# Gated graph network with GRU updates, grouped convolutions and layer normalisation

A Trainium2 kernel in raw Bass, and a series of changes to it. Each change is traced through the code, then its result is given.

The kernel runs 80 steps listed in `GRAPH`; each step applies one of five gated layers to one of 16 graphs. TensorE aggregates messages and forms the gate products in PSUM, ScalarE computes the sigmoids and the tanh and writes the high fp16 halves, VectorE computes `candidate` and `new_state`, and GpSimd computes the kept share and the low halves of `state_lo` and `natural_lo`. The sync queue transposes states between `HT` and the two slots of `NAT`. Finished graphs are turned back, masked, added to the input and normalised, and the first 32 nodes of graphs 0 to 11 feed a batched group convolution in the stages of `BATCH_AT`. Every hand-over between engines is a semaphore wait on a counted increment.

## The inputs

The reference program's inputs, by name, type and shape:

~~~text
x: float32 [16, 512, 128]
adj: float32 [16, 512, 512]
nodemask: float32 [16, 512]
L0_gnn_weight: float32 [5, 128, 128]
L0_gnn_w_ih: float32 [384, 128]
L0_gnn_w_hh: float32 [384, 128]
L0_gnn_b_ih: float32 [384]
L0_gnn_b_hh: float32 [384]
L1_gnn_W1: float32 [5, 128, 256]
L1_gnn_b1: float32 [5, 256]
L1_gnn_W2: float32 [5, 256, 128]
L1_gnn_b2: float32 [5, 128]
L1_gnn_fusion_w: float32 [5]
~~~

## The kernel

This version passes the check below. Parts that the changes do not touch are left out, as marked.

~~~python
from contextlib import ExitStack
from math import e as EULER
import concourse.bass as bass
from concourse import mybir
ALU = mybir.AluOpType
ACT = mybir.ActivationFunctionType
AX_X = mybir.AxisListType.X
F32 = mybir.dt.float32
F16 = mybir.dt.float16
F8 = mybir.dt.float8e4
U32 = mybir.dt.uint32
P = 128
B, N, D = 16, 512, 128
L = 5
NI = N // P
K = B * L
GROUPS = [list(range(25)), [0, 1, 2, 3, 4, 5, 6, 7, 8], [0, 9, 10, 11, 12, 13, 14],
          [6, 7, 8, 12, 13, 14], [3, 4, 5, 9, 10, 11]]
G = len(GROUPS)
HID = 256
NH = HID // P
Q = 4
S = P // Q
NC = B // Q
EPS = 1e-5
WARM_UP = 6
WSCALE = 1024.0
UNSCALE = 1.0 / WSCALE
ROUNDS = [(0, 1, 2, 3),
          (0, 1, 2, 3, 4, 5),
          (0, 1, 2, 3, 5, 4, 6),
          (0, 1, 5, 2, 6, 3, 7, 4),
          (0, 5, 1, 6, 2, 7, 3, 8, 4),
          (6, 7, 9, 4, 5, 8),
          (6, 10, 7, 8, 9),
          (11, 10, 7, 8, 9),
          (11, 10, 12, 8, 9),
          (11, 10, 13, 9),
          (11, 10, 14, 15),
          (11, 12, 13, 14, 15),
          (12, 13, 14, 15),
          (12, 13, 14, 15),
          (12, 13, 14, 15)]
GRAPH = [g for turn in ROUNDS for g in turn]
LAYER = [GRAPH[:t].count(g) for t, g in enumerate(GRAPH)]
STEP_OF = {(g, l): t for t, (g, l) in enumerate(zip(GRAPH, LAYER))}
FIRST = [STEP_OF[b, 0] for b in range(B)]
FINAL = [STEP_OF[b, L - 1] for b in range(B)]
PREV = [STEP_OF[g, l - 1] if l else None for g, l in zip(GRAPH, LAYER)]
BY_DMA = E0 = 12
SPLIT = [l < L - 1 or g < BY_DMA for g, l in zip(GRAPH, LAYER)]
KEPT = [sum(SPLIT[:t + 1]) for t in range(K)]
TURNED = [3 if b < BY_DMA else 1 for b in range(B)]
SCALED = [t + (3 if b < BY_DMA else 2) for b, t in enumerate(TURNED)]
NEW_LAYER = [LAYER.index(l) for l in range(L)]
assert len(GRAPH) == K and FIRST == sorted(FIRST) and FINAL == sorted(FINAL)
assert all(t - p >= 4 for t, p in enumerate(PREV) if p is not None)
CAST_AT = {4: 5, 5: 6, 6: 11, 7: 15, 8: 19, 9: 23, 10: 27, 11: 36, 12: 46, 13: 49, 14: 51, 15: 53}
LOAD_A_AT = {4: 3, 5: 4, 6: 8, 7: 12, 8: 16, 9: 20, 10: 24, 11: 31, 12: 39, 13: 43, 14: 47, 15: 50}
LOAD_X_AT = {4: 2, 5: 3, 6: 9, 7: 15, 8: 25, 9: 28, 10: 34, 11: 37, 12: 44, 13: 46, 14: 48, 15: 51}
assert all(k > CAST_AT.get(b - 3, 0) + 1 for b, k in LOAD_A_AT.items())
assert all(k > FIRST[b - 3] - 3 for b, k in LOAD_X_AT.items())
assert all(FIRST[b] >= k + 3 for b, k in CAST_AT.items())
TAIL = NC - 1
SLOT = [Q * sum(len(m) for m in GROUPS[1:g]) for g in range(1, G + 1)]
PACK = SLOT[-1]
WIDE = P + PACK
BATCH_AT = {"prep": (62, 0), "A01": (64, 0), "A2": (71, 1), "B0": (72, 0), "B1": (72, 1), "S": (73, 0),
            "T": (73, 1), "D": (74, 0), "sum": (75, 0)}
BATCH_MM = {n: i + 1 for i, n in enumerate(("selt", "bdd", "A01", "A2", "B0a", "B0b", "B1a", "B1b", "Sa", "Sb",
                                            "Ta", "Tb", "Da", "Db", "sum"))}
BATCH_EA = {n: i + 1 for i, n in enumerate(("selt", "A01", "A2", "B0a", "B0b", "B1a", "B1b", "Sa", "Sb",
                                            "Ta", "Tb", "Db"))}
BATCH_GP = {n: i + 1 for i, n in enumerate(("zero", "sel", "ge", "le", "br", "bda", "row"))}
EARLY = K - 2
assert E0 == Q * TAIL
COLS_OF = [slice(S if t >= K - Q else 0, N) for t in range(K)]
ROWS_OF = [S if max(m) >= S // 2 else S // 2 for m in GROUPS]
BIAS_ROW = len(GROUPS[0])
assert BIAS_ROW < S
assert ROWS_OF == [S] + [S // 2] * (G - 1)
COL = [sum(Q * r for r in ROWS_OF[:g]) for g in range(G + 1)]
def batch_stage(k, half):
    for name, at in BATCH_AT.items():
        if at == (k, half):
            return name
    return None
# ... lines 88 to 95 left out
def graph_net_kernel(nc, x, adj, nodemask, weight, w_ih, w_hh, b_ih, b_hh, W1, b1, W2, b2, fusion_w, out):
    ctx = ExitStack()
    with ctx:
        def sb(name, shape, dt):
            return ctx.enter_context(nc.sbuf_tensor(name, shape, dt))
        def pb(name, shape):
            return ctx.enter_context(nc.psum_tensor(name, shape, F32))
        def sem(name):
            return ctx.enter_context(nc.semaphore(name))
        A8 = sb("A8", [P, B, NI, N], F8)
        HT = sb("HT", [P, B, 2, N], F16)
        H = sb("H", [P, B, N], F32)
        AS = sb("AS", [P, 3, NI, N], F32)
        XS = sb("XS", [P, 3, NI, D], F32)
        XR = sb("XR", [P, 3, NI, D], F32)
        NAT = sb("NAT", [P, 2, 2, NI, D], F16)
        AG = sb("AG", [P, 2, 2, N], F16)
        Y = sb("Y", [P, 4, NI, D], F32)
        YM = sb("YM", [P, NI, D], F32)
        R = sb("R", [P, N], F32)
        Z = sb("Z", [P, N], F32)
        T = sb("T", [P, N], F32)
        ZH = sb("ZH", [P, N], F32)
        WC = sb("WC", [P, L, 2, 3, D], F16)
        WH = sb("WH", [P, 2, 3, D], F16)
        BRZ = sb("BRZ", [P, 2], F32)
        BHN = sb("BHN", [P, 1], F32)
        IDF = sb("IDF", [P, P], F32)
        I32 = sb("I32", [P, S], F32)
        rows_m, rows_i, rows_h, rows_1 = 0, B * NI, B * NI + 3, B * NI + 6
        ROWS = sb("ROWS", [rows_1 + G * NH, P], F32)
        COLS = sb("COLS", [P, rows_1 + G * NH], F32)
        MASK = COLS[:, 0:rows_i].rearrange("p (b i) -> p b i", b=B)
        BI = COLS[:, rows_i:rows_h]
        BH = COLS[:, rows_h:rows_1]
        B1 = COLS[:, rows_1:].rearrange("p (g j) -> p g j", g=G)
        ST = sb("ST", [P, NI, 6], F32)
        ZST = sb("ZST", [P, 6], F32)
        ZSTB = sb("ZSTB", [P, TAIL, 6], F32)
        MV = sb("MV", [P, 4 + NC, NI, 2], F32)
        VE = sb("VE", [P, 4 + NC, NI + 1], F32)
        RS = sb("RS", [P, 4 + NC, NI + 1], F32)
        NB = sb("NB", [P, 4, NI + 1], F32)
        NHALF = sb("NHALF", [P, G * NC], F32)
        ONE = sb("ONE", [P, 2], F32)
        BD = sb("BD", [P, G, NC, Q, S], F32)
        X1 = sb("X1", [P, NC, D], F32)
        CM = sb("CM", [P, G, S], F32)
        CMT = sb("CMT", [P, G, S], F32)
        FW = sb("FW", [P, G], F32)
        FX = sb("FX", [P, G], F32)
        EC = sb("EC", [P, G], F32)
        FS = sb("FS", [P, 4], F32)
        MS = sb("MS", [P, G], F32)
        DEG = sb("DEG", [P, 3, G * NC], F32)
        DG = [DEG[:, i, :] for i in range(3)]
# ... lines 152 to 154 left out
        YT = sb("YT", [P, COL[G]], F32)
        H1 = sb("H1", [P, NH, G, P], F32)
        S2 = sb("S2", [P, G, D], F32)
        ZO = sb("ZO", [P, D], F32)
        scr = BD[:, :, :, :, :].rearrange("p g c q s -> p (g c q s)")
        WI = scr[:, 0:3 * D].rearrange("p (g e) -> p g e", g=3)
        WHS = scr[:, 3 * D:6 * D].rearrange("p (g e) -> p g e", g=3)
        WL = scr[:, 6 * D:11 * D].rearrange("p (l e) -> p l e", l=L)
        WT = scr[:, 11 * D:15 * D]
        WIT = WT[:, 0:3 * D]
        WLT = scr[:, 14 * D:19 * D].rearrange("p (l e) -> p l e", l=L)
        y_flat = Y[:, :, :, :].rearrange("p s i d -> p (s i d)")
        y_end = G * NC * S
        AM = y_flat[:, 0:y_end].rearrange("p (g c m) -> p g c m", g=G, c=NC)
        AT = y_flat[:, y_end:2 * y_end].rearrange("p (g c m) -> p g c m", g=G, c=NC)
        AB = y_flat[:, 2 * y_end:2 * y_end + NC * S].rearrange("p (c m) -> p c m", c=NC)
        AMF = y_flat[:, 0:y_end].rearrange("p (x m) -> p x m", m=S)
        def y_halves(b):
            return Y[:, b % 4, :, :].rearrange("p i d -> p (i d)").bitcast(F16)\
                .rearrange("p (h i d) -> p h i d", h=2, i=NI)
# ... lines 175 to 182 left out
        XE = as_flat[:, 0:D]
        RE = as_flat[:, D:2 * D]
        ZE = as_flat[:, 2 * D:3 * D]
        TE = as_flat[:, 3 * D:4 * D]
        ZHE = as_flat[:, 4 * D:5 * D]
        HE = as_flat[:, 5 * D:6 * D]
        YE = pA2[:, 0, 0:P]
        AGE = as_flat[:, 7 * D:8 * D].bitcast(F16).rearrange("p (h q n) -> p h q n", h=2, q=Q)
        HP = as_flat[:, 8 * D:9 * D].rearrange("p (q n) -> p q n", q=Q)
        ME = ONE[:, 1:2]
        def as_part(at, n):
            return as_flat[:, 9 * D + at:9 * D + at + n]
        YTB = as_part(0, TAIL * WIDE).rearrange("p (c x) -> p c x", c=TAIL)
        H1B = as_part(720, NH * TAIL * WIDE).rearrange("p (h c x) -> p h c x", h=NH, c=TAIL)
        STB = as_part(2160, TAIL * 2 * P).rearrange("p (c x) -> p c x", c=TAIL)
        S2B = as_part(2928, TAIL * 2 * D).rearrange("p (c j e) -> p c j e", c=TAIL, j=2)
        FUB = as_part(3696, TAIL * D).rearrange("p (c e) -> p c e", c=TAIL)
        BDD = as_part(4080, TAIL * P).rearrange("p (c x) -> p c x", c=TAIL)
        SELT = as_part(4464, P)
        BDA = as_part(2928, TAIL * WIDE).rearrange("p (c x) -> p c x", c=TAIL)
        SEL = as_part(720, P)
        GM = as_part(848, PACK)
        BR = as_part(976, PACK)
        RDB = as_part(0, TAIL * D)
        def packed(t, g):
            return t[:, :, SLOT[g - 1]:SLOT[g]]
        pRE, pZE = [pC[:, i * P:(i + 1) * P] for i in range(2)]
        pHNE, pINE = [pA2[:, 0, i * P:(i + 1) * P] for i in range(2)]
        LAST_BANKS = [pA2[:, 1, :], pC, pA2[:, 0, :], pC, pA2[:, 1, :], pR, pZ]
        LAST_PARTS = [slice(0, 3), slice(3, G)]
        FUT = pF[:, 0:D]
        BACK_BANKS = [pF] * (B - 1) + [pHN]
        AGC = pC[:, 0:S]
        ld_x = [sem(f"ld_x{i}") for i in range(3)]
        ld_xr = [sem(f"ld_xr{i}") for i in range(3)]
        ld_a = [sem(f"ld_a{i}") for i in range(3)]
# ... lines 219 to 252 left out
        BD_STEPS = 4 + Q
# ... lines 254 to 325 left out
        def _(sp):
            def load_x(b):
                if b >= 3:
                    sp.wait_ge(nat_lo, b - 2)
                    sp.wait_ge(x_t, b - 2)
                sp.dma_start(XS[:, b % 3, :, :], x[b, :, :].rearrange("(i p) d -> p i d", p=P)).then_inc(ld_x[b % 3], 16)
            def load_a(b):
                sp.dma_start(AS[:, b % 3, :, :], adj[b, :, :].rearrange("(i p) n -> p i n", p=P)).then_inc(ld_a[b % 3], 16)
            def transpose(t):
                b = GRAPH[t]
                if LAYER[t] == 0:
                    sp.wait_ge(nat_lo, b + 1)
                    sp.dma_start_transpose(HT[:, b, :, :].rearrange("p h (i n) -> p (h i) n", i=NI),
                                           NAT[:, t % 2, :, :, :].rearrange("p h i d -> p (h i d)"))\
                        .then_inc(turn[t % 2], 16)
                else:
                    sp.wait_ge(ag_mm, t - 1)
                    if LAYER[t - 2] == 0 and t >= 4:
                        sp.wait_ge(turn[t % 2], 16 * ((t - 2) // 2))
                    sp.wait_ge(h_lo, KEPT[PREV[t]])
                    sp.dma_start_transpose(NAT[:, t % 2, :, :, :].rearrange("p h i d -> p (h i) d"),
                                           HT[:, b, :, :].rearrange("p h n -> p (h n)"))\
                        .then_inc(turn[t % 2], 16)
            def turn_back(b):
                sp.wait_ge(h_lo, KEPT[FINAL[b]])
                if b < 4:
                    sp.wait_ge(bd_p, BD_STEPS - 1)
# ... lines 353 to 365 left out
            def store_z(c):
                sp.wait_ge(g_zo, 1)
                sp.dma_start(out[Q * c:Q * c + Q, 0:S, :], FUB[:, c, :]).then_inc(st_z, 16)
# ... lines 369 to 374 left out
            load_x(1)
            load_a(1)
            load_x(2)
            load_a(2)
            load_x(3)
            sp.dma_start(WL[:, 1:L, :], weight[1:L, :, :].rearrange("l d e -> d l e")).then_inc(ld_wl, 16)
            for t in range(2, K):
                transpose(t)
                for b in range(BY_DMA):
                    if t == FINAL[b] + 4:
                        turn_back(b)
                for b in range(B):
                    if t == FINAL[b] + SCALED[b] + 5:
# ... lines 388 to 399 left out
        def _(pool):
# ... lines 401 to 414 left out
            def natural_lo(t):
                b = GRAPH[t]
                pool.wait_ge(nat_hi, b + 1)
                g_.tensor_tensor(NAT[:, t % 2, 1, :, :], XS[:, b % 3, :, :], NAT[:, t % 2, 0, :, :],
                                 ALU.subtract).then_inc(nat_lo, 1)
            def first_state(t):
                b = GRAPH[t]
                if t < 2:
                    pool.wait_ge(x_hi, t + 1)
                    pool.wait_ge(x_lo, t + 1)
                else:
                    pool.wait_ge(turn[t % 2], 16 * (t // 2))
                g_.tensor_tensor(H[:, b, :], HT[:, b, 0, :], HT[:, b, 1, :], ALU.add).then_inc(hm, 1)
            def kept_share(k):
                b = GRAPH[k]
                if LAYER[k] == 0:
                    pool.wait_ge(hm, b + 1)
                if k > 0:
                    pool.wait_ge(h_v, k)
                pool.wait_ge(sig_z, k + 1)
                cs = COLS_OF[k]
                g_.tensor_tensor(ZH[:, cs], Z[:, cs], H[:, b, cs], ALU.mult).then_inc(zh_p, 1)
            def halves(b):
                if b > 0:
                    pool.wait_ge(f_y, b)
                pool.wait_ge(back_t[b % 2], 16 * (b // 2 + 1))
                g_.tensor_tensor(YM[:, :, :], y_halves(b)[:, 0], y_halves(b)[:, 1], ALU.add).then_inc(f_sum, 1)
            def state_lo(k):
                b = GRAPH[k]
                pool.wait_ge(h_hi, KEPT[k])
                g_.tensor_tensor(HT[:, b, 1, :], H[:, b, :], HT[:, b, 0, :], ALU.subtract).then_inc(h_lo, 1)
            def residual(b):
                pool.wait_ge(f_ym, b + 1)
                if b >= 4:
                    pool.wait_ge(st_y[b % 4], 32 * (b // 4))
                pool.wait_ge(ld_xr[b % 3], 16 * (b // 3 + 1))
                g_.tensor_tensor(Y[:, b % 4, :, :], YM[:, :, :], XR[:, b % 3, :, :], ALU.add).then_inc(f_y, 1)
            def inverse_root(b):
                w = b % 4
                if b >= 4:
                    pool.wait_ge(f_on, b - 3)
                if b < E0:
                    pool.wait_ge(f_mv, b + 1)
                    g_.tensor_scalar(VE[:, w, 0:NI], MV[:, w, :, 1], 1.0 + EPS, EPS * EPS, ALU.mult, ALU.add)
                    g_.tensor_scalar(VE[:, w, NI:NI + 1], MV[:, w, 0:1, 1], EPS, None, ALU.add).then_inc(f_sc, 1)
                    pool.wait_ge(f_sc, 3 * b + 1)
                    g_.tensor_tensor(RS[:, w, :], VE[:, w, :], NHALF[:, 0:NI + 1], ALU.pow).then_inc(f_sc, 1)
                    pool.wait_ge(f_sc, 3 * b + 2)
                    g_.tensor_tensor(VE[:, w, 0:NI], MV[:, w, :, 0], RS[:, w, 0:NI], ALU.mult)
                    g_.tensor_tensor(VE[:, w, NI:NI + 1], MV[:, w, 0:1, 0], RS[:, w, NI:NI + 1], ALU.mult).then_inc(f_sc, 1)
                    pool.wait_ge(f_sc, 3 * b + 3)
                    g_.tensor_scalar(NB[:, w, :], VE[:, w, :], -1.0, None, ALU.mult).then_inc(f_nb, 1)
                    return
                pool.wait_ge(f_var, b - E0 + 1)
                g_.tensor_tensor(RS[:, w, :], VE[:, w, :], NHALF[:, 0:NI + 1], ALU.pow).then_inc(f_rs, 1)
            def inverse_root_z():
                pool.wait_ge(z_v, 3)
                g_.tensor_tensor(RS[:, 4 + TAIL, 0:1], VE[:, 4 + TAIL, 0:1], NHALF[:, 0:1], ALU.pow).then_inc(z_p, 1)
            def inverse_roots_batch():
                pool.wait_ge(g_z, 3)
                g_.tensor_tensor(RS[:, 4:4 + TAIL, 0], VE[:, 4:4 + TAIL, 0], NHALF[:, 0:TAIL], ALU.pow).then_inc(g_rs, 1)
            def prepare_batch(k):
                at = [sum(len(m) for m in GROUPS[1:g]) for g in range(1, G + 1)]
# ... lines 478 to 496 left out
                elif 59 <= k < 61:
# ... lines 498 to 503 left out
                    if g == G - 1:
                        last.then_inc(g_gp, 1)
                        pool.wait_ge(g_gp, BATCH_GP["bda"])
                        rows = BD[:, 0, 0:TAIL, :, 0:len(GROUPS[0])].rearrange("p c q n -> p (c q) n")
                        g_.tensor_scalar(rows, rows, IDF[:, BIAS_ROW:BIAS_ROW + 1], None, ALU.add).then_inc(g_gp, 1)
                elif k == 57:
                    for g in range(1, G):
# ... lines 511 to 536 left out
            def early_root():
                pool.wait_ge(e_var, 3)
                g_.tensor_tensor(RS[:, 4 + TAIL, 1:2], VE[:, 4 + TAIL, 1:2], NHALF[:, 0:1], ALU.pow).then_inc(e_rs, 1)
            def normalise(b, blocks):
                w = b % 4
                pool.wait_ge(f_nb, b + 1)
                for i in blocks:
                    last = g_.tensor_scalar(Y[:, w, i, :], Y[:, w, i, :], MV[:, w, i, 0:1], RS[:, w, i:i + 1],
                                            ALU.subtract, ALU.mult)
                last.then_inc(f_dn, 1)
# ... lines 547 to 551 left out
            def prepare(k):
                if k == 6:
                    pool.wait_ge(fw_x, 1)
                    g_.tensor_tensor(FW[:, :], EC[:, :], FX[:, :], ALU.pow).then_inc(fw_p, 1)
                elif k == 7:
                    pool.wait_ge(wc_mm, L)
# ... lines 558 to 577 left out
                elif 24 <= k < 24 + G:
# ... lines 579 to 581 left out
                    g_.tensor_scalar(W2S[:, g, :, :].rearrange("p j e -> p (j e)"),
                                     W2S[:, g, :, :].rearrange("p j e -> p (j e)"),
                                     FW[:, g:g + 1], None, ALU.mult).then_inc(w2_p, 1)
                elif 19 <= k < 19 + Q:
                    rows = slice(S * (k - 19), S * (k - 19) + S)
# ... lines 587 to 589 left out
                    if LAYER[k + 2] == 0:
                        pool.wait_ge(hm, GRAPH[k + 2] + 1)
                    link(g_.tensor_tensor(BD[rows, :, :, k - 19, :].rearrange("p g c s -> p (g c) s"),
                                          AT[rows, :, :, :].rearrange("p g c m -> p (g c) m"),
                                          DG[2][rows, :, None].to_broadcast([S, G * NC, S]), ALU.mult))
            natural_lo(0)
            first_state(0)
            natural_lo(1)
            kept_share(0)
            natural_lo(2)
            first_state(1)
            state_lo(0)
            kept_share(1)
            natural_lo(3)
            first_state(2)
            for k in range(2, K):
                if k + 3 < K and LAYER[k + 3] == 0:
# ... lines 607 to 645 left out
        def _(pe):
# ... lines 647 to 656 left out
            def merge(l, bank):
                mm(bank[:, 0:3 * D], WLT[:, l, :], WIT, start=True, stop=True).then_inc(wc_mm, 1)
# ... lines 659 to 698 left out
            def first_gates_of_state():
# ... lines 700 to 712 left out
                split_product(pZ[:, :], WH[:, 0, 1, :], WH[:, 1, 1, :], hi, lo, True, False)
            def gates_of_messages(k, between=lambda: None):
                l, cs = LAYER[k], COLS_OF[k]
                ag = [AG[:, k % 2, h, cs] for h in range(2)]
# ... lines 717 to 719 left out
                pe.wait_ge(ag_lo, k + 1)
                split_product(pR[:, cs], wc[0][0], wc[1][0], ag[0], ag[1], False, True).then_inc(r_mm, 1)
                split_product(pZ[:, cs], wc[0][1], wc[1][1], ag[0], ag[1], False, True).then_inc(z_mm, 1)
                between()
                if k > 0:
                    pe.wait_ge(h_v, k)
                split_product(pIN[:, cs], wc[0][2], wc[1][2], ag[0], ag[1], True, True).then_inc(in_mm, 1)
            def early_aggregate():
                pe.wait_ge(turn[(K - 1) % 2], 16 * ((K - 1) // 2))
# ... lines 729 to 752 left out
            def early_back():
                pe.wait_ge(e_h, 2)
                tr(pA2[:, 0, 0:P], HE, IDF[:, :]).then_inc(e_tr, 1)
            def back(b):
                pe.wait_ge(h_v, FINAL[b] + 1)
                if b == BY_DMA:
                    pe.wait_ge(g_dv, 1)
                if b == E0:
                    pe.wait_ge(g_fu, 2)
                if b == B - 1:
                    pe.wait_ge(t_v, K)
                elif b > BY_DMA:
                    pe.wait_ge(f_ym, b)
                for i in range(NI):
                    last = tr(BACK_BANKS[b][:, i * P:(i + 1) * P], H[:, b, i * P:(i + 1) * P], IDF[:, :])
# ... lines 768 to 774 left out
            def conv_b(h, bank):
# ... lines 776 to 778 left out
                last.then_inc(c_mm, 1)
            def conv_s(groups, bank, behind_first=lambda: None):
                for j, g in enumerate(groups):
                    for h in range(NH):
# ... lines 783 to 797 left out
            def biases(groups, bank):
                pe.wait_ge(b2_v, 1)
                mm(bank, IDF[:, :], B2S[:, groups, :].rearrange("p g e -> p (g e)"), start=True, stop=False)
# ... lines 801 to 947 left out
        def _(act):
            fn = nc.scalar.activation
            def load_x(b):
                act.wait_ge(nat_lo, b - 2)
                if b == 4:
                    act.wait_ge(x_t, 2)
                act.dma_start(XS[:, b % 3, :, :], x[b, :, :].rearrange("(i p) d -> p i d", p=P)).then_inc(ld_x[b % 3], 16)
# ... lines 955 to 972 left out
            def load_a(b):
                if b == 3:
                    act.wait_ge(a0_cast, NI)
                else:
                    act.wait_ge(a_cast, 2 * (b - 3))
                act.dma_start(AS[:, b % 3, :, :], adj[b, :, :].rearrange("(i p) n -> p i n", p=P)).then_inc(ld_a[b % 3], 16)
# ... lines 979 to 982 left out
            def natural_hi(t):
                b = GRAPH[t]
                act.wait_ge(ld_x[b % 3], 16 * (b // 3 + 1))
                if t >= 2:
                    act.wait_ge(ag_mm, t - 1)
                if t >= 4 and LAYER[t - 2] == 0:
                    act.wait_ge(turn[t % 2], 16 * ((t - 2) // 2))
                fn(NAT[:, t % 2, 0, :, :], XS[:, b % 3, :, :], ACT.Copy).then_inc(nat_hi, 1)
# ... lines 991 to 997 left out
            def aggregated_hi(k):
                act.wait_ge(ag_mm, k + 1)
                if k >= 2:
                    act.wait_ge(in_mm, k - 1)
                fn(AG[:, k % 2, 0, :], pA2[:, k % 2, :], ACT.Copy).then_inc(ag_hi, 1)
            def state_hi(k):
                act.wait_ge(h_v, k + 1)
                fn(HT[:, GRAPH[k], 0, :], H[:, GRAPH[k], :], ACT.Copy).then_inc(h_hi, 1)
            def reset_gate(k):
                act.wait_ge(r_mm, k + 1)
                if k > 0:
                    act.wait_ge(t_v, k)
                cs = COLS_OF[k]
                fn(R[:, cs], pR[:, cs], ACT.Sigmoid, bias=BRZ[:, 0:1], scale=UNSCALE).then_inc(sig_r, 1)
            def update_gate(k):
                act.wait_ge(z_mm, k + 1)
                if k > 0:
                    act.wait_ge(zh_p, k)
                    act.wait_ge(e_v, k)
                cs = COLS_OF[k]
                fn(Z[:, cs], pZ[:, cs], ACT.Sigmoid, bias=BRZ[:, 1:2], scale=UNSCALE).then_inc(sig_z, 1)
            def new_gate(k):
                act.wait_ge(u_v, k + 1)
                cs = COLS_OF[k]
                fn(pIN[:, cs], T[:, cs], ACT.Tanh, bias=BI[:, 2:3], scale=UNSCALE).then_inc(n_a, 1)
            def masked(b):
                act.wait_ge(f_mm, b - BY_DMA + 1)
                act.wait_ge(f_y, b)
                for i in range(NI):
                    last = fn(YM[:, i, :], BACK_BANKS[b][:, i * P:(i + 1) * P], ACT.Copy, scale=MASK[:, b, i:i + 1])
                last.then_inc(f_ym, 1)
# ... lines 1029 to 1037 left out
            def normalise(b, blocks=range(NI)):
                w = b % 4
                act.wait_ge(f_nb, b + 1)
                if b < E0:
                    n = b % Q
                    fn(X1[S * n:S * n + S, b // Q, :], Y[0:S, w, 0, :], ACT.Identity,
                       bias=NB[0:S, w, NI:NI + 1], scale=RS[0:S, w, NI:NI + 1]).then_inc(f_x1, 1)
                    blocks = list(blocks)[1:] + [0]
                for i in blocks:
                    if b < E0 and i == 0:
                        act.wait_ge(f_x1, b + 1)
                    last = fn(Y[:, w, i, :], Y[:, w, i, :], ACT.Identity,
                              bias=NB[:, w, i:i + 1], scale=RS[:, w, i:i + 1])
                last.then_inc(f_on, 1)
# ... lines 1052 to 1065 left out
            def batch(stage):
                if stage == "prep":
                    act.wait_ge(g_mm, BATCH_MM["selt"])
                    fn(SELT, pC[:, 0:P], ACT.Copy).then_inc(g_ea, 1)
                elif stage == "A01":
                    act.wait_ge(g_mm, BATCH_MM["A01"])
                    fn(YTB[:, 0:2, :].rearrange("p c x -> p (c x)"), pC[:, 0:2 * WIDE], ACT.Copy).then_inc(g_ea, 1)
                elif stage == "A2":
                    act.wait_ge(g_mm, BATCH_MM["A2"])
                    fn(YTB[:, 2, :], pC[:, 0:WIDE], ACT.Copy).then_inc(g_ea, 1)
                elif stage in ("B0", "B1"):
                    h = int(stage[1])
                    act.wait_ge(g_mm, BATCH_MM[stage + "a"])
                    act.wait_ge(g_dv, 1)
                    fn(H1B[:, h, :, 0:P], wide[0], ACT.Relu, bias=B1[:, 0, h:h + 1]).then_inc(g_ea, 1)
                    act.wait_ge(g_mm, BATCH_MM[stage + "b"])
                    for g in range(1, G):
                        last = fn(packed(H1B[:, h, :, P:WIDE], g), packed(short, g), ACT.Relu, bias=B1[:, g, h:h + 1])
                    last.then_inc(g_ea, 1)
                elif stage == "S":
                    act.wait_ge(g_mm, BATCH_MM["Sa"])
                    act.wait_ge(g_gp, BATCH_GP["zero"])
                    n = len(GROUPS[0])
                    fn(STB[:, :, 0:P].rearrange("p c (q n) -> p c q n", q=Q)[:, :, :, 0:n],
                       wide[0].rearrange("p c (q n) -> p c q n", q=Q)[:, :, :, 0:n], ACT.Copy).then_inc(g_ea, 1)
                    act.wait_ge(g_mm, BATCH_MM["Sb"])
                    fn(STB[:, :, P:WIDE], short, ACT.Copy).then_inc(g_ea, 1)
                elif stage == "T":
                    for j, name in enumerate(("Ta", "Tb")):
                        act.wait_ge(g_mm, BATCH_MM[name])
                        fn(S2B[:, :, j, :], wide[j], ACT.Copy).then_inc(g_ea, 1)
                elif stage == "D":
                    act.wait_ge(g_mm, BATCH_MM["Db"])
                    fn(RDB, pF[:, 0:TAIL * D], ACT.Relu).then_inc(g_ea, 1)
            act.dma_start(XS[:, 0, :, :], x[0, :, :].rearrange("(i p) d -> p i d", p=P)).then_inc(ld_x[0], 16)
            for row, src in ((rows_i, b_ih.rearrange("(g p) -> g p", p=P)),
                             (rows_h, b_hh.rearrange("(g p) -> g p", p=P)),
                             (rows_m, nodemask.rearrange("b (i p) -> (b i) p", p=P)),
                             (rows_1, b1.rearrange("g (j p) -> (g j) p", p=P))):
                act.dma_start(ROWS[row:row + src.shape[0], :], src).then_inc(ld_r, 16)
            act.wait_ge(consts, 1)
            fn(FS[:, 3:4], ONE[:, 0:1], ACT.Sigmoid)
# ... lines 1108 to 1112 left out
            act.wait_ge(wi_t, 1)
            fn(WT, pIN[:, :], ACT.Copy).then_inc(wi_v, 1)
            merged_hi(0, pIN)
            natural_hi(1)
            aggregated_hi(0)
            transposed_hi(1, pF)
            act.wait_ge(cols_v, 1)
            reset_gate(0)
            update_gate(0)
            load_a(3)
            natural_hi(2)
            new_gate(0)
            aggregated_hi(1)
            for k in range(1, K):
                if 2 < k < K - 1:
                    aggregated_hi(k + 1)
                if k + 3 < K and LAYER[k + 3] == 0:
                    natural_hi(k + 3)
                load_weights(k)
                for b in range(B):
# ... lines 1133 to 1135 left out
                        load_x(b)
                    if k == FINAL[b]:
                        load_xr(b)
                if at := batch_stage(k, 0):
                    batch(at)
                for b in range(B):
                    if k == FINAL[b] + SCALED[b] + 1 and b < E0:
                        normalise(b)
                if SPLIT[k - 1]:
                    state_hi(k - 1)
                if 3 <= k < L + 2:
                    merged_hi(k - 2, pF if (k - 2) % 2 else pC)
                if at := batch_stage(k, 1):
# ... lines 1149 to 1186 left out
        def _(dve):
# ... lines 1188 to 1193 left out
            def transposed_lo(t, bank):
                dve.wait_ge(x_hi, t + 1)
                v.tensor_tensor(HT[:, t, 1, :], bank[:, :], HT[:, t, 0, :], ALU.subtract).then_inc(x_lo, 1)
            def split_lo(dst_hi, dst_lo, bank):
                return v.scalar_tensor_tensor(out=dst_lo, in0=bank[:, 0:3 * D].rearrange("p (g d) -> p g d", g=3),
                                              scalar=WSCALE, in1=dst_hi, op0=ALU.mult, op1=ALU.subtract)
# ... lines 1200 to 1202 left out
            def cast_first(i):
                dve.wait_ge(ld_a0[i], 16)
                ins = v.tensor_scalar(A8[:, 0, i, :], AS[:, 0, i, :], 0.0, None, ALU.not_equal, saturate=False)
                ins.then_inc(a0_cast, 1)
            def cast_half(b, h):
                dve.wait_ge(ld_a[b % 3], 16 * (b // 3 + (b % 3 > 0)))
                v.tensor_scalar(A8[:, b, 2 * h:2 * h + 2, :].rearrange("p i n -> p (i n)"),
                                AS[:, b % 3, 2 * h:2 * h + 2, :].rearrange("p i n -> p (i n)"), 0.0, None,
                                ALU.not_equal, saturate=False).then_inc(a_cast, 1)
            def aggregated_lo(k):
                dve.wait_ge(ag_hi, k + 1)
                v.tensor_tensor(AG[:, k % 2, 1, :], pA2[:, k % 2, :], AG[:, k % 2, 0, :],
                                ALU.subtract).then_inc(ag_lo, 1)
            def candidate(k):
                cs = COLS_OF[k]
                dve.wait_ge(sig_r, k + 1)
                v.scalar_tensor_tensor(out=T[:, cs], in0=pHN[:, cs], scalar=BHN[:, 0:1], in1=R[:, cs],
                                       op0=ALU.add, op1=ALU.mult).then_inc(t_v, 1)
                dve.wait_ge(t_v, k + 1)
                dve.wait_ge(in_mm, k + 1)
                v.tensor_tensor(T[:, cs], pIN[:, cs], T[:, cs], ALU.add).then_inc(u_v, 1)
            def new_state(k):
                cs = COLS_OF[k]
                dve.wait_ge(n_a, k + 1)
                v.scalar_tensor_tensor(out=pIN[:, cs], in0=Z[:, cs], scalar=1.0, in1=pIN[:, cs],
                                       op0=ALU.subtract, op1=ALU.mult).then_inc(e_v, 1)
                dve.wait_ge(e_v, k + 1)
                dve.wait_ge(zh_p, k + 1)
                v.tensor_tensor(H[:, GRAPH[k], cs], ZH[:, cs], pIN[:, cs], ALU.subtract).then_inc(h_v, 1)
            def early_lo():
                dve.wait_ge(e_hi, 1)
                v.tensor_tensor(AGE[:, 1, Q - 1, :], AGC, AGE[:, 0, Q - 1, :], ALU.subtract).then_inc(e_lo, 1)
            def early_candidate():
                dve.wait_ge(e_r, 1)
                dve.wait_ge(e_mm, 2)
                v.scalar_tensor_tensor(out=TE, in0=pHNE, scalar=BHN[:, 0:1], in1=RE,
                                       op0=ALU.add, op1=ALU.mult).then_inc(e_t, 1)
                dve.wait_ge(e_t, 1)
                v.tensor_tensor(TE, pINE, TE, ALU.add).then_inc(e_t, 1)
            def early_state():
                dve.wait_ge(e_n, 1)
                v.scalar_tensor_tensor(out=pINE, in0=ZE, scalar=1.0, in1=pINE,
                                       op0=ALU.subtract, op1=ALU.mult).then_inc(e_h, 1)
                dve.wait_ge(e_h, 1)
                dve.wait_ge(e_zh, 1)
                v.tensor_tensor(HE, ZHE, pINE, ALU.subtract).then_inc(e_h, 1)
            def early_stats():
                dve.wait_ge(e_tr, 1)
                dve.wait_ge(ld_e, 16)
                v.scalar_tensor_tensor(out=YE, in0=pA2[:, 0, 0:P], scalar=ME, in1=XE,
                                       op0=ALU.mult, op1=ALU.add).then_inc(e_y, 1)
                dve.wait_ge(e_y, 1)
                v.bn_stats(ZST[:, :], YE).then_inc(e_var, 1)
                dve.wait_ge(e_var, 1)
                v.bn_aggr(MV[:, 4 + TAIL, 1, :], ZST[:, :]).then_inc(e_var, 1)
                dve.wait_ge(e_var, 2)
                v.tensor_scalar(VE[:, 4 + TAIL, 1:2], MV[:, 4 + TAIL, 1:2, 1], EPS, None, ALU.add).then_inc(e_var, 1)
            def early_x():
                dve.wait_ge(e_rs, 1)
                v.tensor_scalar(X1[:, TAIL, :], YE, MV[:, 4 + TAIL, 1, 0:1], RS[:, 4 + TAIL, 1:2],
                                ALU.subtract, ALU.mult).then_inc(e_x, 1)
            def masked(b):
                if b < BY_DMA:
                    dve.wait_ge(f_sum, b + 1)
                    src = YM[:, :, :]
                else:
                    dve.wait_ge(f_mm, b - BY_DMA + 1)
                    dve.wait_ge(f_y, b)
                    src = BACK_BANKS[b][:, :].rearrange("p (i d) -> p i d", i=NI)
                v.tensor_tensor(YM[:, :, :], src, MASK[:, b, :].unsqueeze(2).to_broadcast([P, NI, D]), ALU.mult).then_inc(f_ym, 1)
            def stats_of_rows(b):
                dve.wait_ge(f_y, b + 1)
                for i in range(NI):
                    last = v.bn_stats(ST[:, i, :], Y[:, b % 4, i, :])
                last.then_inc(f_st, 1)
            def variances(b):
# ... lines 1279 to 1282 left out
                for i in range(NI):
                    last = v.bn_aggr(MV[:, w, i, :], ST[:, i, :])
                last.then_inc(f_mv, 1)
                if b < E0:
                    return
                dve.wait_ge(f_mv, b + 1)
                v.tensor_scalar(VE[:, w, 0:NI], MV[:, w, :, 1], 1.0 + EPS, EPS * EPS, ALU.mult, ALU.add)
                v.tensor_scalar(VE[:, w, NI:NI + 1], MV[:, w, 0:1, 1], EPS, None, ALU.add).then_inc(f_var, 1)
            def stats(b):
                if b > 0:
                    dve.wait_ge(f_mv, b)
                stats_of_rows(b)
                variances(b)
            def scales(b):
                w = b % 4
                dve.wait_ge(f_rs, b - E0 + 1)
                v.scalar_tensor_tensor(out=NB[:, w, 0:NI], in0=MV[:, w, :, 0], scalar=-1.0, in1=RS[:, w, 0:NI],
                                       op0=ALU.mult, op1=ALU.mult).then_inc(f_nb, 1)
            def normalise(b, blocks):
                w = b % 4
                for i in blocks:
                    last = v.tensor_scalar(Y[:, w, i, :], Y[:, w, i, :], MV[:, w, i, 0:1], RS[:, w, i:i + 1],
                                           ALU.subtract, ALU.mult)
                last.then_inc(f_dv, 1)
            def masked_residual(b):
                dve.wait_ge(f_mm, b - BY_DMA + 1)
                dve.wait_ge(st_y[b % 4], 32 * (b // 4))
                dve.wait_ge(ld_xr[b % 3], 16 * (b // 3 + 1))
# ... lines 1311 to 1315 left out
            def softmax_shift():
                dve.wait_ge(ld_f, 16)
                link(v.tensor_reduce(FS[:, 1:2], FW[:, :], AX_X, ALU.max))
                v.tensor_scalar(FX[:, :], FW[:, :], FS[:, 1:2], None, ALU.subtract).then_inc(fw_x, 1)
            def softmax_scale():
                dve.wait_ge(fw_p, 1)
                link(v.tensor_reduce(FS[:, 2:3], FW[:, :], AX_X, ALU.add))
                link(v.reciprocal(FS[:, 0:1], FS[:, 2:3]))
                link(v.tensor_scalar(FW[:, :], FW[:, :], FS[:, 0:1], None, ALU.mult))
            def sum_degrees():
                dve.wait_ge(am_p, 1)
                link(v.tensor_reduce(DG[0], AMF, AX_X, ALU.add))
                link(v.tensor_scalar(DG[2], DG[0], 0.0, None, ALU.is_equal))
                v.tensor_tensor(DG[0], DG[0], DG[2], ALU.add)
                link(v.tensor_scalar(DG[1], DG[2], -1.0, 1.0, ALU.mult, ALU.add))
                link(v.transpose(CMT[:, :, :].bitcast(U32).rearrange("p g s -> p (g s)"),
                                 CM[:, :, :].bitcast(U32).rearrange("p g s -> p (g s)")))
                v.tensor_tensor(DG[2].rearrange("p (g c) -> p g c", g=G), DG[1].rearrange("p (g c) -> p g c", g=G),
                                CMT[:, :, 0:1].to_broadcast([P, G, NC]), ALU.mult).then_inc(deg_v, 1)
            def transpose_adjacency():
                dve.wait_ge(am_p, 2)
# ... lines 1337 to 1345 left out
            def prepare(k):
# ... lines 1347 to 1355 left out
                        last = v.tensor_copy(I32[S * q:S * q + S, :], IDF[S * q:S * q + S, S * q:S * q + S])
                    last.then_inc(cols_v, 1)
                elif k == 5:
                    softmax_shift()
                elif k == 8:
                    softmax_scale()
                elif k == 14:
                    sum_degrees()
                elif k == 17:
                    transpose_adjacency()
                elif k == 18:
                    scale_biases()
            wide = [t[:, 0:TAIL * P].rearrange("p (c x) -> p c x", c=TAIL) for t in (pC, pF)]
            def batch_matrices():
# ... lines 1370 to 1375 left out
                link(v.tensor_tensor(STB[:, :, WIDE:WIDE + G - 1],
                                     pC[:, None, P + 1:P + G].to_broadcast([P, TAIL, G - 1]),
                                     FW[:, None, 1:G].to_broadcast([P, TAIL, G - 1]), ALU.mult))
                v.tensor_tensor(blocks, blocks, BR[:, None, :].to_broadcast([P, TAIL, PACK]), ALU.add).then_inc(g_dv, 1)
            def batch_first():
                dve.wait_ge(g_mm, BATCH_MM["Da"])
                v.scalar_tensor_tensor(out=FUB[:, :, :], in0=wide[0], scalar=0.0, in1=X1[:, 0:TAIL, :],
                                       op0=ALU.max, op1=ALU.add).then_inc(g_fu, 1)
            def batch_sum():
                dve.wait_ge(g_mm, BATCH_MM["sum"])
                dve.wait_ge(g_fu, 1)
                v.tensor_tensor(FUB[:, :, :], wide[1], FUB[:, :, :], ALU.add).then_inc(g_fu, 1)
                dve.wait_ge(g_fu, 2)
                for c in range(TAIL):
# ... lines 1390 to 1395 left out
                dve.wait_ge(g_z, 2)
                v.tensor_scalar(VE[:, 4:4 + TAIL, 0], MV[:, 4:4 + TAIL, 0, 1], EPS, None, ALU.add).then_inc(g_z, 1)
            def batch_normalise():
                dve.wait_ge(g_rs, 1)
# ... lines 1400 to 1403 left out
            def stats_z():
                dve.wait_ge(c_mm, 8)
                v.bn_stats(ZST[:, :], FUT).then_inc(z_v, 1)
                dve.wait_ge(z_v, 1)
                v.bn_aggr(MV[:, 4 + TAIL, 0, :], ZST[:, :]).then_inc(z_v, 1)
                dve.wait_ge(z_v, 2)
                v.tensor_scalar(VE[:, 4 + TAIL, 0:1], MV[:, 4 + TAIL, 0:1, 1], EPS, None, ALU.add).then_inc(z_v, 1)
            def normalise_z():
                dve.wait_ge(z_p, 1)
                v.tensor_scalar(ZO[:, :], FUT, MV[:, 4 + TAIL, 0, 0:1], RS[:, 4 + TAIL, 0:1],
                                ALU.subtract, ALU.mult).then_inc(z_o, 1)
            transposed_lo(0, pF)
            dve.wait_ge(wh_hi, 1)
# ... lines 1417 to 1424 left out
            v.tensor_tensor(BRZ[:, :], BI[:, 0:2], BH[:, 0:2], ALU.add)
            v.tensor_scalar(BHN[:, :], BH[:, 2:3], WSCALE, None, ALU.mult).then_inc(cols_v, 1)
            aggregated_lo(0)
            transposed_lo(1, pF)
# ... lines 1429 to 1431 left out
            aggregated_lo(1)
            for k in range(1, K):
                new_state(k - 1)
                if k == EARLY:
                    early_state()
                if k == 2:
                    cast_half(3, 1)
                if 2 < k < K - 1:
                    aggregated_lo(k + 1)
                if k == 1:
                    cast_half(2, 0)
                    cast_half(2, 1)
                if k == EARLY - 1:
# ... lines 1445 to 1499 left out
_INS = ['x', 'adj', 'nodemask', 'L0_gnn_weight', 'L0_gnn_w_ih', 'L0_gnn_w_hh', 'L0_gnn_b_ih', 'L0_gnn_b_hh',
        'L1_gnn_W1', 'L1_gnn_b1', 'L1_gnn_W2', 'L1_gnn_b2', 'L1_gnn_fusion_w']
def kernel(**inputs):
# ... lines 1503 to 1507 left out
    for name in _INS:
        a = _np.ascontiguousarray(inputs[name])
        arrays[f"in_{name}_dram"] = a
        args.append(nc.dram_tensor(f"in_{name}_dram", a.shape, mybir.dt.from_np(a.dtype), kind="ExternalInput").ap())
    args.append(nc.dram_tensor("out_dram", (B, N, D), F32, kind="ExternalOutput").ap())
# ... lines 1513 to 1516 left out
~~~

## The check

Each version is built for the chip and then run in the instruction-level simulator with its race detector on. The run must end, and the outputs must be finite and agree with the reference within bounds. A version can fail by a data race (a PSUM bank conflict among them), a semaphore race, a deadlock, NaN or inf, wrong values, a read of memory that it has not written, or a refusal by the build. The simulator fills memory that was never written with NaN and refuses most reads of bytes that still belong to an earlier tile.

## Change 1, to the kernel above

This one passes the check and is taken as given; a later change starts from it.

~~~diff
--- before.py
+++ after.py
@@ -34,11 +34,9 @@
           (6, 7, 9, 4, 5, 8),
           (6, 10, 7, 8, 9),
           (11, 10, 7, 8, 9),
-          (11, 10, 12, 8, 9),
-          (11, 10, 13, 9),
-          (11, 10, 14, 15),
-          (11, 12, 13, 14, 15),
-          (12, 13, 14, 15),
+          (11, 10, 12, 8, 9, 13, 14, 15),
+          (11, 10, 12, 9, 11, 13, 14, 15),
+          (10, 11, 12, 13, 14, 15),
           (12, 13, 14, 15),
           (12, 13, 14, 15)]
 GRAPH = [g for turn in ROUNDS for g in turn]
@@ -47,7 +45,7 @@
 FIRST = [STEP_OF[b, 0] for b in range(B)]
 FINAL = [STEP_OF[b, L - 1] for b in range(B)]
 PREV = [STEP_OF[g, l - 1] if l else None for g, l in zip(GRAPH, LAYER)]
-BY_DMA = E0 = 12
+BY_DMA = 10
 SPLIT = [l < L - 1 or g < BY_DMA for g, l in zip(GRAPH, LAYER)]
 KEPT = [sum(SPLIT[:t + 1]) for t in range(K)]
 TURNED = [3 if b < BY_DMA else 1 for b in range(B)]
@@ -65,7 +63,7 @@
 SLOT = [Q * sum(len(m) for m in GROUPS[1:g]) for g in range(1, G + 1)]
 PACK = SLOT[-1]
 WIDE = P + PACK
-BATCH_AT = {"prep": (62, 0), "A01": (64, 0), "A2": (71, 1), "B0": (72, 0), "B1": (72, 1), "S": (73, 0),
+BATCH_AT = {"prep": (62, 0), "A01": (64, 0), "A2": (70, 1), "B0": (72, 0), "B1": (72, 1), "S": (73, 0),
             "T": (73, 1), "D": (74, 0), "sum": (75, 0)}
 BATCH_MM = {n: i + 1 for i, n in enumerate(("selt", "bdd", "A01", "A2", "B0a", "B0b", "B1a", "B1b", "Sa", "Sb",
                                             "Ta", "Tb", "Da", "Db", "sum"))}
@@ -73,7 +71,7 @@
                                             "Ta", "Tb", "Db"))}
 BATCH_GP = {n: i + 1 for i, n in enumerate(("zero", "sel", "ge", "le", "br", "bda", "row"))}
 EARLY = K - 2
-assert E0 == Q * TAIL
+E0 = Q * TAIL
 COLS_OF = [slice(S if t >= K - Q else 0, N) for t in range(K)]
 ROWS_OF = [S if max(m) >= S // 2 else S // 2 for m in GROUPS]
 BIAS_ROW = len(GROUPS[0])
@@ -209,6 +207,7 @@
         pRE, pZE = [pC[:, i * P:(i + 1) * P] for i in range(2)]
         pHNE, pINE = [pA2[:, 0, i * P:(i + 1) * P] for i in range(2)]
         LAST_BANKS = [pA2[:, 1, :], pC, pA2[:, 0, :], pC, pA2[:, 1, :], pR, pZ]
+        MASKP = pF[:, N - B * NI:N].rearrange("p (b i) -> p b i", b=B)
         LAST_PARTS = [slice(0, 3), slice(3, G)]
         FUT = pF[:, 0:D]
         BACK_BANKS = [pF] * (B - 1) + [pHN]
@@ -595,9 +594,9 @@
             natural_lo(0)
             first_state(0)
             natural_lo(1)
+            first_state(1)
             kept_share(0)
             natural_lo(2)
-            first_state(1)
             state_lo(0)
             kept_share(1)
             natural_lo(3)
@@ -757,6 +756,7 @@
                 pe.wait_ge(h_v, FINAL[b] + 1)
                 if b == BY_DMA:
                     pe.wait_ge(g_dv, 1)
+                    pe.wait_ge(f_ym, BY_DMA)
                 if b == E0:
                     pe.wait_ge(g_fu, 2)
                 if b == B - 1:
@@ -1120,9 +1120,9 @@
             reset_gate(0)
             update_gate(0)
             load_a(3)
-            natural_hi(2)
             new_gate(0)
             aggregated_hi(1)
+            natural_hi(2)
             for k in range(1, K):
                 if 2 < k < K - 1:
                     aggregated_hi(k + 1)
@@ -1139,7 +1139,7 @@
                 if at := batch_stage(k, 0):
                     batch(at)
                 for b in range(B):
-                    if k == FINAL[b] + SCALED[b] + 1 and b < E0:
+                    if k == FINAL[b] + SCALED[b] and b < E0:
                         normalise(b)
                 if SPLIT[k - 1]:
                     state_hi(k - 1)
~~~

## Change 2, to the kernel above

~~~diff
--- before.py
+++ after.py
@@ -1286,8 +1286,7 @@
                 if b < E0:
                     return
                 dve.wait_ge(f_mv, b + 1)
-                v.tensor_scalar(VE[:, w, 0:NI], MV[:, w, :, 1], 1.0 + EPS, EPS * EPS, ALU.mult, ALU.add)
-                v.tensor_scalar(VE[:, w, NI:NI + 1], MV[:, w, 0:1, 1], EPS, None, ALU.add).then_inc(f_var, 1)
+                v.tensor_scalar(VE[:, w, 0:NI], MV[:, w, :, 1], 1.0 + EPS, EPS * EPS, ALU.mult, ALU.add).then_inc(f_var, 1)
             def stats(b):
                 if b > 0:
                     dve.wait_ge(f_mv, b)
@@ -1435,6 +1434,7 @@
                 if k == EARLY:
                     early_state()
                 if k == 2:
+                    cast_half(3, 0)
                     cast_half(3, 1)
                 if 2 < k < K - 1:
                     aggregated_lo(k + 1)
~~~

The change stops `variances` from writing column `NI` of `VE` for graphs from `E0` on, and adds `cast_half(3, 0)` at step 2 on VectorE. Two things are to be checked: whether nothing that reaches the output depends on column `NI` of `VE` or `RS` for those graphs, and whether each `a_cast` count still stands for the halves that its waiters, `load_a` among them, expect.

`inverse_root` still raises all of `VE[:, w, :]`, so for graphs 12 to 15 column `NI` holds the product that graphs 8 to 11 left there. The result lands in `RS[:, w, NI:NI + 1]`. The printed readers of that column stand under `if b < E0:`, in `inverse_root` and in ScalarE's `normalise`; `scales` reads `0:NI`, and the other `normalise` functions read one column per row block. Nothing that reaches the output depends on it.

Each `cast_half` adds one to `a_cast`. `load_a(b)` waits for `2 * (b - 3)`, so graph 3 owns counts 5 and 6. `CAST_AT` starts at graph 4, and `A8[:, 3, 0:2, :]` must be written in the passing kernel, so half 0 is already cast, as count 5. The added call writes those bytes again as count 6, and `cast_half(3, 1)` becomes 7. TensorE's waits, which are not printed, were counted for one cast per half. With 5 before half 0, nothing orders that read with the second write; with 6 before both halves, the read of half 1 no longer waits for `cast_half(3, 1)`. Either way there is a race on `A8`. The rewrite of half 0 stores equal bytes, but the later counts are shifted too: the wait of `load_a(6)`, issued later at step 8, takes 6 for both halves.

Verdict: it fails with a data race.

Result: the version failed with a data race.

~~~text
RaceCondition: Single-core race (core 0)
READ(A8) without proper synchronization with prior op WRITE(A8) which is DVE instruction #28, but this READ is only synchronized with DVE instructions through #27.
Prior Instruction I-5644 : DVE TensorScalarPtr wait:S[ld_a0]>=16 out=[dt.float8e4@A8_set+6144:[[32768, 128], [1, 1024]]] in=[dt.float32@AS_set:[[6144, 128], [1, 1024]], 0] op0=AluOpType.not_equal reverse0=False op1=AluOpType.bypass reverse1=False apply_transpose=False is_tensor_scalar_addr=False is_scalar_tensor_tensor=False is_tensor_tensor_scan=False negate_second_output=False  update:S[a_cast]++1
[cut]
~~~

## Change 3, on top of change 1

This one passes the check and is taken as given; a later change starts from it.

~~~diff
--- before.py
+++ after.py
@@ -1264,12 +1264,13 @@
             def masked(b):
                 if b < BY_DMA:
                     dve.wait_ge(f_sum, b + 1)
-                    src = YM[:, :, :]
+                    src, mask = YM[:, :, :], MASKP
                 else:
+                    mask = MASK
                     dve.wait_ge(f_mm, b - BY_DMA + 1)
                     dve.wait_ge(f_y, b)
                     src = BACK_BANKS[b][:, :].rearrange("p (i d) -> p i d", i=NI)
-                v.tensor_tensor(YM[:, :, :], src, MASK[:, b, :].unsqueeze(2).to_broadcast([P, NI, D]), ALU.mult).then_inc(f_ym, 1)
+                v.tensor_tensor(YM[:, :, :], src, mask[:, b, :].unsqueeze(2).to_broadcast([P, NI, D]), ALU.mult).then_inc(f_ym, 1)
             def stats_of_rows(b):
                 dve.wait_ge(f_y, b + 1)
                 for i in range(NI):
@@ -1359,6 +1360,8 @@
                     softmax_shift()
                 elif k == 8:
                     softmax_scale()
+                elif k == 9:
+                    v.tensor_copy(MASKP, MASK)
                 elif k == 14:
                     sum_degrees()
                 elif k == 17:
~~~

## Change 4, on top of change 3

~~~diff
--- before.py
+++ after.py
@@ -1139,7 +1139,7 @@
                 if at := batch_stage(k, 0):
                     batch(at)
                 for b in range(B):
-                    if k == FINAL[b] + SCALED[b] and b < E0:
+                    if k == FINAL[b] + SCALED[b] + 1 and b < E0:
                         normalise(b)
                 if SPLIT[k - 1]:
                     state_hi(k - 1)
~~~

The change moves ScalarE's `normalise(b)` for graphs below `E0` one step later, to `FINAL[b] + SCALED[b] + 1`. Two things are to be checked: whether the `g_mm` wait of `batch("A2")` can be met given the place of `normalise(11)` and its `f_x1` increment in ScalarE's order, and whether the waits on `f_on`, such as that in `inverse_root`, can still be met at the later step.

`FINAL[11]` is 67 and `SCALED[11]` is 3, so `normalise(11)` now runs in ScalarE's step 71. `A2` stands at (70, 1), one step ahead of it. `normalise(10)` runs in step 70 before that stage, so `f_x1` has 11 increments. `A2` produces chunk 2, `YTB[:, 2, :]`, and `X1[:, 2, :]` holds graphs 8 to 11, with rows 96 to 127 written by `normalise(11)` as the twelfth increment.

The circle closes here. ScalarE stands at `act.wait_ge(g_mm, BATCH_MM["A2"])`, which asks for 4, while `selt`, `bdd` and `A01` give 3. The fourth comes from TensorE's `A2` product, which reads that chunk of `X1`, so it needs `f_x1` 12 and sees 11. The twelfth is behind ScalarE's wait in a strict FIFO, so neither engine moves.

`inverse_root(b)` waits for `f_on` to reach `b - 3`, which is `normalise(b - 4)`. These now run in steps 32, 34, 36, 38, 44, 45, 47, 54, 60, 68, 70 and 71. `FINAL[4]` to `FINAL[15]` are 37, 38, 40, 47, 53, 61, 66, 67, 76, 77, 78 and 79, each later. Those waits alone stop nothing; the wait for `g_mm` deadlocks the kernel.

Verdict: it deadlocks.

Result: the version deadlocked.

~~~text
DeadlockException: Deadlock detected!
simulate(): machine quiescent with 9 timeline(s) still parked — deadlock:
  Core 0: PE waits for ACT, ACT waits for PE.
  Core 0: PE is stuck at I-3682 (EventSemaphore, just before kernel.py:820): f_x1 (Sem187) is 11 and must be >= 12. ACT I-5365 (Activation, kernel.py:1043) would add 1, but comes 8 instructions after I-5351, where ACT is stuck.
  Core 0: ACT is stuck at I-5351 (Activation, kernel.py:1075): g_mm (Sem193) is 3 and must be >= 4. PE I-3683 (Matmult, kernel.py:820) would add 1, but comes 1 instruction after I-3682, where PE is stuck; 11 more instructions would add to it.
[cut]
~~~

## Change 5, to the kernel above

~~~diff
--- before.py
+++ after.py
@@ -378,7 +378,7 @@
             load_a(2)
             load_x(3)
             sp.dma_start(WL[:, 1:L, :], weight[1:L, :, :].rearrange("l d e -> d l e")).then_inc(ld_wl, 16)
-            for t in range(2, K):
+            for t in [2, 4, 3, *range(5, K)]:
                 transpose(t)
                 for b in range(BY_DMA):
                     if t == FINAL[b] + 4:
@@ -466,7 +466,7 @@
                     g_.tensor_scalar(NB[:, w, :], VE[:, w, :], -1.0, None, ALU.mult).then_inc(f_nb, 1)
                     return
                 pool.wait_ge(f_var, b - E0 + 1)
-                g_.tensor_tensor(RS[:, w, :], VE[:, w, :], NHALF[:, 0:NI + 1], ALU.pow).then_inc(f_rs, 1)
+                g_.tensor_tensor(RS[:, w, 0:NI], VE[:, w, 0:NI], NHALF[:, 0:NI], ALU.pow).then_inc(f_rs, 1)
             def inverse_root_z():
                 pool.wait_ge(z_v, 3)
                 g_.tensor_tensor(RS[:, 4 + TAIL, 0:1], VE[:, 4 + TAIL, 0:1], NHALF[:, 0:1], ALU.pow).then_inc(z_p, 1)
~~~

The change makes the sync queue issue `transpose(4)` before `transpose(3)`, and narrows the power in `inverse_root` for graphs from `E0` on to columns `0:NI`. Two things are to be checked: whether the waits of `transpose(4)` on `ag_mm`, `turn` and `h_lo` can be met without `transpose(3)`, and whether no reader needs `RS[:, w, NI:NI + 1]` of those graphs.

`transpose(4)` is graph 0 at layer 1. It waits for `ag_mm` 3, for `turn[0]` 16 and for `h_lo` at `KEPT[0]`, which is 1. `ag_mm` 3 covers steps 0 to 2, all of layer 0, whose `NAT` data come from `natural_hi` and `natural_lo`. `turn[0]` counts even steps, and `transpose(2)` is still issued first. `state_lo(0)` gives `h_lo` 1; it stands in GpSimd's prologue ahead of any wait on `turn`, and it needs `state_hi(0)` and `new_state(0)`. `transpose(3)` supplies only `HT[:, 3]` and `turn[1]`, first wanted by step 3's work. The two transfers touch `NAT` slots 0 and 1 and `HT` graphs 0 and 3, so they share no bytes, and both stay on one transposing queue. The waits are met.

For graphs 12 to 15 `scales` reads `RS[:, w, 0:NI]`, and the `normalise` functions read `RS[:, w, i:i + 1]` with `i` a row block below `NI`. The read of `RS[0:S, w, NI:NI + 1]` stands under `if b < E0:`. No reader needs the omitted column.

Verdict: it passes the check.

Result: the version passed the check.
